# A change to a kernel

A Trainium2 kernel in raw Bass for eight cores. Each change is traced through the code before it is run; then its result is given, and at the end why.

## The inputs

From the reference program:

~~~python
kernel_name = 'mk_decoder_postln_d1_seqx_r8_95b9ea'
~~~

The reference program's inputs, by name, type and shape, before any split over the cores:

~~~text
x: float32 [16, 56, 256]
ctx_2048: float32 [16, 1500, 256]
mask_BxS2_ik0: int32 [16, 1500]
L0_attn_Wq: float32 [256, 256]
L0_attn_bq: float32 [256]
L0_attn_Wk: float32 [256, 128]
L0_attn_bk: float32 [128]
L0_attn_Wv: float32 [256, 128]
L0_attn_bv: float32 [128]
L0_attn_Wo: float32 [256, 256]
L0_attn_bo: float32 [256]
L0_attn_Wr: float32 [256, 16]
L0_attn_br: float32 [16]
L0_xattn_Wq: float32 [256, 256]
L0_xattn_bq: float32 [256]
L0_xattn_Wk: float32 [256, 256]
L0_xattn_bk: float32 [256]
L0_xattn_Wv: float32 [256, 256]
L0_xattn_bv: float32 [256]
L0_xattn_Wo: float32 [256, 256]
L0_xattn_bo: float32 [256]
L0_xattn_ln_gamma: float32 [256]
L0_xattn_ln_beta: float32 [256]
L0_xattn_residual_scale: float32 []
L0_ffn_weight_up: float32 [1024, 256]
L0_ffn_weight_down: float32 [256, 1024]
L0_ffn_norm_weight: float32 [256]
L0_ffn_gamma: float32 [256]
~~~

## The kernel

This version passes the check below. Parts that the changes do not touch are left out, as marked.

~~~python
from contextlib import ExitStack
import numpy as np
import concourse.bass as bass
from concourse import mybir
F32 = mybir.dt.float32
F32R = mybir.dt.float32r
BF16 = mybir.dt.bfloat16
I32 = mybir.dt.int32
ALU = mybir.AluOpType
ACT = mybir.ActivationFunctionType
AX = mybir.AxisListType
CORES = 8
BATCH, SEQ, D = 16, 56, 256
B = BATCH // CORES
CTX = 1500
NH, HD = 16, 16
NKV = 8
HID = 1024
SLOT = 64
KD = D // 128
HB = HID // 128
HG = 4
HN = HID // HG
CT = 125
NT = CTX // CT
NCH = 3
CH = CTX // NCH
TPC = NT // NCH
CHUNKS = B * NCH
PIECES = 2 + TPC
PAIR = 2 * SEQ
HQ = 4 * SEQ
CYCLES = B * NT // 2
RING = 4
PR = 4
CR = 3
CS = 4
WP = 4
HC = CH // 2
BEFORE = 18
LATE = (1, 1, 2, 2, 1, 1, 2, 2, 1, 1, 2, 2)
DOWN_MAGNITUDES = (0, 1, 1, 2)
FIRST_LATE = 3
LOWS = {4: 2, 5: 6}
SUMS_AT = 3
TERNARY_AT = (4, 5, 5, 6, 6, 9, 9, 10)
FINISH_AT = (7, 8)
LATE_ROWS_AT = 3
GAIN_AT = 8
WARM_FIRST, WARM_LOAD, WARM_OUT, WARM_NORM = 14, 6, 3, 23
SCALE = float(HD) ** -0.5
CLIP = 50.0
EXP_MAX = float(np.exp(np.float64(CLIP)))
EXP_MIN = float(np.exp(np.float64(-CLIP)))
NEG = -1e30
MAGIC = 1.5 * 2.0 ** 23
QB = 127.0
R_BV1, R_BO1 = 384, 512
R_BO2, R_LNG, R_LNB, R_NW, R_FG, R_LATE = 0, 256, 512, 768, 1024, 1280
K_ID, K_DH, K_COS, K_SIN = 0, 128, 144, 160
C_BQ2, C_BK2, C_BV2, C_BR, C_RS = 176, 178, 180, 182, 183
C_HALF, C_BQ2H = 184, 186
K_ALL = 188
F_QK, F_ALL = KD * 128, KD * 512
H_ALL = KD * D + KD * HC
def spread(ap, axis, n):
    ap = ap.unsqueeze(axis)
    shape = list(ap.shape)
    shape[axis] = n
    return ap.to_broadcast(shape)
def build(nc, x, first, consts, values_0, ctx_0b, w_k, w_v1, ctx_in, mask, w_o, w_q2, w_o2, w_up, w_down,
          rows_early, rows_late, out):
    with ExitStack() as ctx:
        def sb(name, shape, dt=F32):
            return ctx.enter_context(nc.sbuf_tensor(name, shape, dt))
        def sem(name):
            return ctx.enter_context(nc.semaphore(name))
        SC = ctx.enter_context(nc.psum_tensor("SC", [128, 3, 2, 512], F32))
        A = [ctx.enter_context(nc.psum_tensor(f"A{i}", [128, 512], F32)) for i in range(2)]
        W = [SC[:, 2, i, :] for i in range(2)]
        ring = [W[0], W[1], A[0], A[1]]
        S = [SC[:, i // 2, i % 2, :] for i in range(4)]
        S4 = SC[:, 0:2, :, :].rearrange("p s a n -> p (s a) n")
        consts_sb = sb("consts_sb", [128, KD * 32 + K_ALL])
        w1r = consts_sb[:, 0:KD * 32].rearrange("p (k n) -> p k n", k=KD)
        kc = consts_sb[:, KD * 32:KD * 32 + K_ALL]
        ident = kc[:, K_ID:K_ID + 128]
        d2 = kc[:, C_HALF:C_HALF + 2]
        dh = kc[0:SLOT, K_DH:K_DH + 16]
        rl = sb("rl", [128, R_LATE])
        sgam, lng_rs = (rl[:, r:r + D] for r in (R_FG, R_LNG))
        ones = sb("ones", [128, 128])
# ... lines 93 to 107 left out
        nbr = sb("nbr", [128, 1])
# ... lines 109 to 117 left out
        chi = sb("chi", [128, CS, 2, KD, HC], F32R)
        clo = sb("clo", [128, CS, 2, KD, HC], F32R)
        kst = [sb(f"kst{b}", [128, KD, CTX]) for b in range(B)]
        v2 = [sb(f"v2_{b}", [128, NT, NH // 2, 4, HD]) for b in range(B)]
        with ExitStack() as lent:
            def early(name, shape, dt=F32):
                return lent.enter_context(nc.sbuf_tensor(name, shape, dt))
            first_sb = early("first_sb", [128, F_ALL])
            half0 = early("half0", [128, H_ALL])
            half1 = early("half1", [128, KD, HC])
            wk_raw = early("wk_raw", [128, KD * D])
            wv1 = early("wv1", [128, KD, 128])
            brow = early("brow", [1, R_BO1])
            wo = early("wo", [128, KD, D])
            wq2 = early("wq2", [128, KD, D])
# ... lines 133 to 142 left out
            pT = early("pT", [128, NKV, 128])
            oT = rcos[:, 0:D].rearrange("p (k n) -> p k n", k=KD)
            x1T = qkr[:, 0:D].rearrange("p (k n) -> p k n", k=KD)
            er = early("er", [SLOT, SLOT])
            sg = [early(f"sg{i}", [SLOT, SEQ + 4]) for i in range(3)]
            m8 = early("m8", [SLOT, 8])
            negm = early("negm", [SLOT, SEQ], BF16)
# ... lines 150 to 160 left out
        xTt = first_sb[:, 0:F_QK].rearrange("p (k n) -> p k n", k=KD)
        w1 = first_sb[:, F_QK:F_ALL].rearrange("p (k n) -> p k n", k=KD)
        wv_raw = half0[:, 0:KD * D]
        c0_raw = [half0[:, KD * D:H_ALL].rearrange("p (k n) -> p k n", k=KD), half1[:, :, :]]
# ... lines 165 to 167 left out
        P = [sb(f"P{i}", [CT, NH * SEQ]) for i in range(PR)]
# ... lines 169 to 186 left out
        first_in = sem("first_in")
        consts_in = sem("consts_in")
        brow_in = sem("brow_in")
        wv1_in = sem("wv1_in")
        wk_in = sem("wk_in")
        re_in = sem("re_in")
        x_in = sem("x_in")
# ... lines 194 to 203 left out
        set_ones = sem("set_ones")
# ... lines 205 to 220 left out
        qk_ready = sem("qk_ready")
        route_ready = sem("route_ready")
        v1_ready = sem("v1_ready")
# ... lines 224 to 226 left out
        er_ready = sem("er_ready")
        sig_steps = sem("sig_steps")
        negm_ready = sem("negm_ready")
        sel_ready = sem("sel_ready")
        vbd_ready = [sem(f"vbd_ready{j}") for j in range(2)]
        qT_ready = sem("qT_ready")
        kT_ready = sem("kT_ready")
        qT_copied = sem("qT_copied")
# ... lines 235 to 238 left out
        s1_sub = sem("s1_sub")
# ... lines 240 to 261 left out
        chi0_ready = [sem(f"chi0_ready{h}") for h in range(2)]
        chi_ready = sem("chi_ready")
        chi_late_ready = sem("chi_late_ready")
        clo0_ready = [sem(f"clo0_ready{h}") for h in range(2)]
# ... lines 266 to 296 left out
        VALUES = range(2, PIECES)
        ORDER = [(n, r) for n in range(CHUNKS) for r in ((*VALUES, 0, 1) if n < 2 else (0, 1, *VALUES))]
        RINGS = [i % RING if i < BEFORE else i % 2 for i in range(len(ORDER))]
        def between(c):
            return BEFORE + sum(LATE[:c]), BEFORE + sum(LATE[:c + 1])
        def chunk_in(n):
            return c_in[(n - 1) % CR], 16 * ((n - 1) // CR) + 16
        def high_made(n):
            return (chi_ready, n) if n < FIRST_LATE else (chi_late_ready, n - FIRST_LATE + 1)
        def raw(n):
            return craw[:, (n - 1) % CR, :, :, :]
        def bank_of(i):
            return ring[RINGS[i]]
        def last_piece(ring_bank, end):
            return max((j for j in range(end) if RINGS[j] == ring_bank), default=None)
        def k_count(i):
            return sum(r < 2 for _, r in ORDER[:i + 1])
        def v_count(i):
            return sum(r >= 2 for _, r in ORDER[:i + 1])
        def hT_group(part, g):
            n = HB // HG
            return hT[part][:, n * g:n * g + n, :].rearrange("p k n -> p (k n)")
        def steps_at(c, cycles):
            return [step for step, cycle in enumerate(cycles) if cycle == c]
        def ternary_part(i, part):
            n = KD * HID // WP
            return (up_raw, down_raw)[i], slice(n * part, n * part + n)
        def at(n, r):
            return ORDER.index((n, r))
        def chunk_end(n):
            return max(at(n, r) for r in range(PIECES)) + 1
        block = ctx.enter_context(nc.Block())
        @block.sync
        def _(sp):
            def chunk(n):
                if n > CR:
                    sp.wait_ge(clo_ready, n - CR)
                sp.dma_start(raw(n), ctx_in[n - 1, :, :, :, :]).then_inc(c_in[(n - 1) % CR], 16)
            sp.dma_start(first_sb[:, :], first).then_inc(first_in, 16)
            sp.dma_start(consts_sb[:, :], consts).then_inc(consts_in, 16)
            sp.dma_start(half0[:, :], values_0).then_inc(half_in[0], 16)
            sp.dma_start(half1[:, :, :], ctx_0b).then_inc(half_in[1], 16)
            sp.dma_start(wk_raw[:, :], w_k).then_inc(wk_in, 16)
            chunk(1)
            sp.dma_start(wv1[:, :, :], w_v1).then_inc(wv1_in, 16)
            chunk(2)
            sp.dma_start(wo[:, :, :], w_o).then_inc(wo_in, 16)
            sp.dma_start(xt[:, :], x).then_inc(x_in, 16)
            sp.dma_start(re[:, :], rows_early[R_BO1:R_BO1 + D].partition_broadcast(128)).then_inc(re_in, 16)
            chunk(3)
            sp.dma_start(wq2[:, :, :], w_q2).then_inc(wq2_in, 16)
            sp.dma_start(mski[:, :], mask).then_inc(mask_in, 16)
            sp.dma_start(up_raw[:, :], w_up).then_inc(up_in, 16)
            sp.dma_start(down_raw[:, :], w_down).then_inc(down_in, 16)
            chunk(4)
            sp.dma_start(rl[:, :], rows_late.partition_broadcast(128)).then_inc(rl_in, 16)
            sp.dma_start(wo2[:, :, :], w_o2).then_inc(wo2_in, 16)
            chunk(5)
            sp.wait_ge(y3_ready, 1)
            sp.dma_start(out[0, :, :], y3[0:SEQ, :]).then_inc(y_out, 16)
            sp.wait_ge(y_out, 16 * B)
        @block.tensor
        def _(te):
            def queries_keys():
                te.wait_ge(first_in, 16)
                for k in range(KD):
                    te.matmul(S[2][:, 0:384], xTt[:, k, :], w1[:, k, :], start=k == 0, stop=False)
                te.wait_ge(set_ones, 1)
                te.wait_ge(brow_in, 16)
                te.matmul(S[2][:, 0:384], ones[0:1, :], brow[0:1, 0:384], start=False, stop=True).then_inc(qk_ready, 1)
            def route():
                te.wait_ge(consts_in, 16)
                for b in range(B):
                    for k in range(KD):
                        mm = te.matmul(S[3][32 * b:32 * b + 32, 0:SLOT], w1r[:, k, :],
                                       xTt[:, k, SLOT * b:SLOT * b + SLOT], start=k == 0, stop=k == KD - 1)
                mm.then_inc(route_ready, 1)
            def turn_queries_keys():
                te.wait_ge(roped, 1)
                for j in range(2):
                    mm = te.transpose(S[0][:, 128 * j:128 * j + 128], qkr[:, 128 * j:128 * j + 128], ident)
                mm.then_inc(qT_ready, 1)
                te.transpose(S[1][:, 0:128], qkr[:, 256:384], ident).then_inc(kT_ready, 1)
            def self_scores():
                te.wait_ge(qT_copied, 1)
                te.wait_ge(kbd_ready, 1)
                te.wait_ge(er_ready, 1)
                for j in range(2):
                    for b in range(B):
                        for rg in range(4):
                            rows_g = slice(32 * rg, 32 * rg + 32)
                            mm = te.matmul(S[rg][SLOT * b:SLOT * b + SLOT, PAIR * j:PAIR * j + PAIR],
                                           qT[rows_g, j, SLOT * b:SLOT * b + SLOT], kbd[rows_g, b, :, :],
                                           start=j == 0, stop=False)
                mm.then_inc(s1_dots, 1)
            def masks():
                te.wait_ge(s1_dots, 1)
                te.wait_ge(sel_ready, 1)
                te.wait_ge(negm_ready, 1)
                for j in range(2):
                    for rg in range(4):
                        for e in range(2):
                            for b in range(B):
                                rows_b = slice(32 * b, 32 * b + 32)
                                c = PAIR * j + SEQ * e
                                mm = te.matmul(S[rg][SLOT * b:SLOT * b + SLOT, c:c + SEQ],
                                               sel[rows_b, 4 * rg + 2 * j + e, :], negm[rows_b, :],
                                               start=False, stop=j == e == 1)
                mm.then_inc(s1_ready, 1)
            def self_values():
                te.wait_ge(wv1_in, 16)
                te.wait_ge(s1_sub, 2)
                for b in range(B):
                    for k in range(KD + 1):
                        for j in range(2):
                            o = S[3 - j][SLOT * j:SLOT * j + SLOT, 128 * b:128 * b + 128]
                            if k < KD:
                                te.matmul(o, xTt[:, k, SLOT * b:SLOT * b + SLOT], wv1[:, k, :], start=k == 0, stop=False)
                            else:
                                mm = te.matmul(o, ones[0:1, 0:SLOT], brow[0:1, R_BV1:R_BO1], start=False, stop=True)
                mm.then_inc(v1_ready, 1)
            def turn_exponentials():
                te.wait_ge(p1_exp, 2)
                for g in range(NKV):
                    mm = te.transpose(S[g // 4][:, 128 * (g % 4):128 * (g % 4) + 128],
                                      pe[:, 128 * g:128 * g + 128], ident)
                    if g % 4 == 3:
                        mm.then_inc(pT_ready, 1)
            def self_products():
                for j in range(2):
                    te.wait_ge(vbd_ready[j], 1)
                te.wait_ge(pTa_copied, 1)
                te.wait_ge(pTb_copied, 1)
                for g in range(NKV):
                    for b in range(B):
                        c = 128 * (g // 4) + SLOT * b
                        mm = te.matmul(S[0][32 * (g % 4):32 * (g % 4) + 32, c:c + SLOT], vbd[:, b, g, :],
                                       pT[:, g, SLOT * b:SLOT * b + SLOT], start=True, stop=True)
                mm.then_inc(oT_ready, 1)
            def turn_reciprocals():
                te.wait_ge(p1_wide, 1)
                for h in range(2):
                    mm = te.matmul(S[2][:, 128 * h:128 * h + 128], st_wide[:, 128 * h:128 * h + 128], ident, start=True, stop=True)
                mm.then_inc(recT_ready, 1)
            def self_project():
                te.wait_ge(wo_in, 16)
                te.wait_ge(oT_copied, 1)
                for k in range(KD):
                    mm = te.matmul(S[1][:, 0:D], oT[:, k, :], wo[:, k, :], start=k == 0, stop=k == KD - 1)
                mm.then_inc(o1_ready, 1)
            def turn_rows():
                te.wait_ge(y1_normed, 1)
                for j in range(KD):
                    mm = te.transpose(S[2][:, 128 * j:128 * j + 128], x1[:, 128 * j:128 * j + 128], ident)
                mm.then_inc(x1T_ready, 1)
            def cross_queries():
                te.wait_ge(wq2_in, 16)
                te.wait_ge(x1T_copied, 1)
                for j in range(KD):
                    for k in range(KD):
                        mm = te.matmul(S[3 - 3 * j][:, 0:128], wq2[:, k, 128 * j:128 * j + 128],
                                       x1T[:, k, :], start=k == 0, stop=k == KD - 1)
                    mm.then_inc(q2_ready, 1)
            products = ((0, 0), (1, 0), (0, 1))
            def bank_free(ring_bank, end=len(ORDER)):
                before = last_piece(ring_bank, end)
                if before is not None:
                    if ORDER[before][1] < 2:
                        te.wait_ge(k_ready, k_count(before))
                    else:
                        te.wait_ge(v_ready, v_count(before))
# ... lines 468 to 501 left out
            def parts(first, last, steps):
                for s in steps:
                    for i in range(first, last):
                        product(i, s)
            def pieces(first, last):
                for i in range(first, last):
                    parts(i, i + 1, range(3))
            def scores(c):
                b, i = divmod(2 * c, NT)
                if i % TPC == 0:
                    te.wait_ge(k_ready, max(k_count(at(b * NCH + i // TPC, r)) for r in range(2)))
                if c == 0:
                    for k in range(KD):
                        te.wait_ge(qbd_ready[k], 2)
                else:
                    te.wait_ge(p2_exp, 2 * c)
                for h in range(2):
                    for r in range(KD):
                        for rg in range(4):
                            rows_g = slice(32 * rg, 32 * rg + 32)
                            n = HQ * h + PAIR * r
                            mm = te.matmul(S[rg][0:CT, n:n + PAIR], kst[b][rows_g, r, CT * (i + h):CT * (i + h) + CT],
                                           qbd[rows_g, b, r, :, :], start=h == r == 0, stop=h == r == 1)
                mm.then_inc(s2_ready, 1)
# ... lines 526 to 547 left out
            def out_bias():
                te.wait_ge(rl_in, 16)
                te.wait_ge(wo2_in, 16)
                te.wait_ge(num_steps, 2)
                te.matmul(A[0][:, 0:D], ones[0:1, :], rl[0:1, R_BO2:R_BO2 + D], start=True, stop=False)
                for k in range(KD):
                    te.matmul(A[0][:, 0:D], spread(kc[:, C_BV2 + k], 1, 128), wo2[:, k, :], start=False, stop=False)
            def out_project():
                te.wait_ge(num_steps, 3)
                for k in range(KD):
                    te.wait_ge(o2_ready, k + 1)
                    mm = te.matmul(A[0][:, 0:D], o2T[:, k, :], wo2[:, k, :], start=False, stop=k == KD - 1)
                mm.then_inc(d3_ready, 1)
            def keep_warm(bank, n):
                for _ in range(n):
                    te.matmul(bank[:, 0:512], warm_w[:, :], spread(warm_w[:, :], 1, 4), start=True, stop=True)
            te.wait_ge(set_warm, 1)
            keep_warm(S[0], WARM_FIRST)
            queries_keys()
            route()
            keep_warm(S[0], WARM_LOAD)
            parts(0, 2, (0,))
            turn_queries_keys()
            parts(2, 4, (0,))
            parts(0, 4, (1,))
            self_scores()
            parts(0, 2, (2,))
            parts(4, 6, (0,))
            parts(2, 4, (2,))
            masks()
            parts(4, 6, (1, 2))
            parts(6, 8, range(3))
            self_values()
            turn_exponentials()
            parts(8, 10, range(2))
            self_products()
            turn_reciprocals()
            parts(8, 10, (2,))
            pieces(10, 11)
            self_project()
            pieces(11, 14)
            turn_rows()
            pieces(14, 16)
            cross_queries()
            pieces(16, BEFORE)
            for c in range(CYCLES):
                scores(c)
                if c > 0:
# ... lines 596 to 598 left out
                if c == SUMS_AT:
                    bank_free(3)
                    te.wait_ge(w_abs, 2 * WP)
                    te.matmul(A[1][:, 0:2 * WP], ones[:, :], wsum[:, :, :].rearrange("p i w -> p (i w)"),
                              start=True, stop=True).then_inc(w_sums, 1)
            weigh(B * NT - 2)
            weigh(B * NT - 1)
# ... lines 606 to 619 left out
            def turn(g):
                te.wait_ge(h_ready, g + 1)
                for k in range(HN // 128):
                    mm = te.transpose(turned[g][:, 128 * k:128 * k + 128], th[:, HN * g + 128 * k:HN * g + 128 * k + 128],
                                      ident)
                mm.then_inc(hT_ready, 1)
            def down(g, part):
                te.wait_ge((hThi_ready, hTlo_ready)[part], g + 1)
                for k in range(HB // HG * g, HB // HG * (g + 1)):
                    mm = te.matmul(W[1][:, 0:D], hT[part][:, k, :], wdn[:, k, :],
                                   start=part == 0 and k == 0, stop=part == 1 and k == HB - 1)
                return mm
# ... lines 632 to 641 left out
        def _(se):
            def split_weights(i):
                hi, r = ((wv[0], wv_raw), (wk[0], wk_raw[:, :]))[i]
                se.wait_ge((half_in[0], wk_in)[i], 16)
                se.copy(hi[:, :, :].rearrange("p k n -> p (k n)"), r).then_inc(whi_ready, 1)
            def self_values(j):
                rows_j = slice(SLOT * j, SLOT * j + SLOT)
                se.wait_ge(set_zero, 4)
                se.wait_ge(v1_ready, 1)
                se.copy(vbd[rows_j, :, :, HD * j:HD * j + HD].rearrange("p b g d -> p (b g) d"),
                        S[3 - j][rows_j, 0:D].rearrange("p (h d) -> p h d", d=HD)).then_inc(vbd_ready[j], 1)
            def take_piece(i):
                n, r = ORDER[i]
                b, c = divmod(n, NCH)
                bank = bank_of(i)
                se.wait_ge(piece_ready, i + 1)
                if r < 2:
                    se.activation(kst[b][:, r, CH * c:CH * c + CH], bank[:, 0:CH], ACT.Identity,
                                  bias=kc[:, C_BK2 + r:C_BK2 + r + 1]).then_inc(k_ready, 1)
                else:
                    se.copy(v2[b][0:CT, TPC * c + r - 2, :, 0:4:3, :],
                            bank[0:CT, 0:D].rearrange("p (g e d) -> p g e d", e=2, d=HD)).then_inc(v_ready, 1)
            def take_pieces(first, last):
                for i in range(first, last):
                    take_piece(i)
            def split_high(n):
                arrived, count = chunk_in(n)
                se.wait_ge(arrived, count)
                se.copy(chi[:, n % CS, :, :, :], raw(n)).then_inc(chi_ready, 1)
            def magnitudes(part):
                n = KD * HID // WP
                cols = slice(n * part, n * part + n)
                se.wait_ge(up_in, 16)
                se.activation(wup[:, :, :].rearrange("p k n -> p (k n)")[:, cols], up_raw[:, cols], ACT.Abs,
                              accum_out=wsum[:, 0, part:part + 1]).then_inc(w_abs, 1)
            def self_exponentials(j):
                se.wait_ge(s1_sub, j + 1)
                se.activation(pe4[:, :, j, :], pe4[:, :, j, :], ACT.Exp, scale=SCALE).then_inc(p1_exp, 1)
            def exponentials(t):
                se.wait_ge(s2_ready, t // 2 + 1)
                if t >= PR:
                    se.wait_ge(pv_done, t - PR + 1)
                n = HQ * (t % 2)
                o = P[t % PR][:, :].rearrange("p (g n) -> p g n", g=4)
                for g in (slice(0, 2), slice(2, 4)) if t == B * NT - 1 else (slice(0, 4),):
                    se.activation(o[:, g, :], S4[0:CT, g, n:n + HQ], ACT.Exp, bias=mbias[:, t:t + 1],
                                  scale=mscale[:, t:t + 1]).then_inc(p2_exp, 1)
            se.dma_start(brow[:, :], rows_early[0:R_BO1].partition_broadcast(1)).then_inc(brow_in, 16)
            se.wait_ge(set_ones, 2)
            se.activation(table[:, :], neg_half[:, :], ACT.Exp)
            se.wait_ge(set_cols, 1)
            se.wait_ge(route_ready, 1)
            se.activation(er[:, :], S[3][0:SLOT, 0:SLOT], ACT.Exp, bias=nbr[0:SLOT, :], scale=-1.0).then_inc(er_ready, 1)
            split_weights(0)
            se.wait_ge(half_in[1], 16)
            se.copy(chi[:, 0, 1, :, :], c0_raw[1]).then_inc(chi0_ready[1], 1)
            se.wait_ge(qT_ready, 1)
            se.copy(qT[:, :, :].rearrange("p j n -> p (j n)"), S[0][:, 0:256]).then_inc(qT_copied, 1)
            split_weights(1)
            split_high(1)
            take_pieces(0, 4)
            split_high(2)
            self_exponentials(0)
            take_pieces(4, 5)
            self_exponentials(1)
            take_pieces(5, 6)
            self_values(1)
            for h, copied in enumerate((pTa_copied, pTb_copied)):
                se.wait_ge(pT_ready, h + 1)
                se.copy(pT[:, 4 * h:4 * h + 4, :].rearrange("p g n -> p (g n)"), S[h]).then_inc(copied, 1)
            take_pieces(6, 8)
            se.wait_ge(recT_ready, 1)
            se.copy(recT[:, :], S[2][:, 0:D]).then_inc(recT_copied, 1)
            take_pieces(8, 10)
            take_pieces(10, 11)
            for part in range(2):
                magnitudes(part)
            take_pieces(11, 13)
            magnitudes(2)
            take_pieces(13, 14)
            se.wait_ge(x1T_ready, 1)
            se.copy(x1T[:, :, :].rearrange("p j n -> p (j n)"), S[2][:, 0:256]).then_inc(x1T_copied, 1)
            magnitudes(3)
            take_pieces(14, 16)
            src = S[0][:, 0:128].rearrange("p (b q) -> p b q", b=B)[:, :, 0:SEQ]
            se.wait_ge(q2_ready, 2)
            for e in range(2):
                se.activation(qbd[:, :, 1, e, :], src, ACT.Identity, bias=kc[:, C_BQ2H + e:C_BQ2H + e + 1],
                              scale=kc[:, C_HALF + e:C_HALF + e + 1]).then_inc(qbd_ready[1], 1)
            take_pieces(16, BEFORE)
            se.wait_ge(set_mask, 2)
            for c in range(CYCLES):
                exponentials(2 * c)
# ... lines 735 to 742 left out
            se.wait_ge(xqT_ready, 1)
            se.activation(xqT[:, 0, :], W[0][:, 0:128], ACT.Identity, bias=neg_magic[:, :]).then_inc(xqT_copied[0], 1)
            se.wait_ge(s5_ready, 1)
            for g in range(HG):
                se.wait_ge(up_ready, g + 1)
                se.activation(th[:, HN * g:HN * g + HN], S[g][:, 0:HN], ACT.Tanh, scale=s5).then_inc(tanh_ready, 1)
            for g in range(HG):
                se.wait_ge(hT_ready, g + 1)
# ... lines 751 to 754 left out
        def _(ge):
            ge.memset(ones[:, :], 1.0).then_inc(set_ones, 1)
            ge.memset(neg_half[:, :], -0.5).then_inc(set_ones, 1)
            ge.memset(neg_magic[:, :], -MAGIC).then_inc(set_ones, 1)
            ge.memset(half[:, :], 0.5).then_inc(set_ones, 1)
            for b in range(B):
                ge.memset(v2[b][:, :, :, 1:3, :], 1.0).then_inc(set_den, 1)
            def weights_low(i):
                hi, lo, r = ((wv[0], wv[1], wv_raw), (wk[0], wk[1], wk_raw[:, :]))[i]
                ge.wait_ge(whi_ready, i + 1)
                ge.tensor_tensor(lo[:, :, :].rearrange("p k n -> p (k n)"), r,
                                 hi[:, :, :].rearrange("p k n -> p (k n)").bitcast(F32), ALU.subtract)\
                  .then_inc(wlo_ready, 1)
            ge.wait_ge(consts_in, 16)
            ge.tensor_copy(sel[:, :, :], spread(dh, 2, SLOT)).then_inc(sel_ready, 1)
            ge.wait_ge(half_in[0], 16)
            ge.tensor_copy(chi[:, 0, 0, :, :], c0_raw[0]).then_inc(chi0_ready[0], 1)
            weights_low(0)
            ge.wait_ge(chi0_ready[1], 1)
            ge.tensor_tensor(clo[:, 0, 1, :, :], c0_raw[1], chi[:, 0, 1, :, :].bitcast(F32), ALU.subtract)\
              .then_inc(clo0_ready[1], 1)
            weights_low(1)
            ge.wait_ge(x_in, 16)
            ge.wait_ge(re_in, 16)
            ge.wait_ge(s1_sub, 2)
            ge.tensor_tensor(xb[:, :], xt[:, :], re[:, :], ALU.add).then_inc(xb_ready, 1)
            ge.wait_ge(set_ones, 2)
            ge.wait_ge(y1_eps, 1)
            ge.tensor_tensor(rstd1[:, :], eps1[:, :], neg_half[:, :], ALU.pow).then_inc(y1_rstd, 1)
            def late_high(n):
                arrived, count = chunk_in(n)
                ge.wait_ge(arrived, count)
                if n >= CS:
                    ge.wait_ge(piece_ready, chunk_end(n - CS))
                ge.tensor_copy(chi[:, n % CS, :, :, :], raw(n)).then_inc(chi_late_ready, 1)
            ge.wait_ge(y1_normed, 1)
            for n in range(FIRST_LATE, CHUNKS):
                late_high(n)
            for o, of, power, s in ((rstd, eps, neg_half, 1), (root, eps, half, 2), (scale3, eps, neg_half, 2),
                                    (rstd3, eps3, neg_half, 3), (rstd, eps, neg_half, 4)):
                ge.wait_ge(eps_ready, s)
                ge.tensor_tensor(o, of, power[:, :], ALU.pow).then_inc(pow_done, 1)
        @block.vector
        def _(ve):
            heads = "p (h d) -> p h d"
            def split_low(n):
                ve.wait_ge(*high_made(n))
                if n >= CS:
                    ve.wait_ge(piece_ready, chunk_end(n - CS))
                ve.tensor_tensor(clo[:, n % CS, :, :, :], raw(n),
                                 chi[:, n % CS, :, :, :].bitcast(F32), ALU.subtract).then_inc(clo_ready, 1)
            def down_magnitudes(part):
                ve.wait_ge(down_in, 16)
                _, cols = ternary_part(1, part)
                ve.tensor_reduce(wsum[:, 1, part:part + 1], down_raw[:, cols], AX.X, ALU.add,
                                 apply_absolute_value=True).then_inc(w_abs, 1)
            sig = [0]
            def sig_step(ins):
                sig[0] += 1
                ins.then_inc(sig_steps, 1)
            def sig_wait():
                ve.wait_ge(sig_steps, sig[0])
            def route(part):
                if part == 0:
                    ve.wait_ge(er_ready, 1)
                    sig_step(ve.tensor_scalar(er[:, :], er[:, :], 1.0, None, ALU.add))
                    sig_wait()
                    sig_step(ve.reciprocal(sg[0][:, 0:SEQ], er[:, 0:SEQ]))
                elif part <= 4:
                    now, nxt = sg[0 if part == 1 else 1 + part % 2], sg[1 + (part - 1) % 2]
                    sig_wait()
                    sig_step(ve.max(m8[:, :], now[:, :]))
                    sig_wait()
                    sig_step(ve.match_replace(nxt[:, :], m8[:, :], now[:, :], -1.0))
                else:
                    sig_wait()
                    ve.tensor_scalar(negm[:, :], sg[2][:, 0:SEQ], 0.0, NEG, ALU.is_ge, ALU.mult).then_inc(negm_ready, 1)
            def ternary(step):
                i, part = divmod(step, WP)
                r, cols = ternary_part(i, part)
                o = (wup, wdn)[i][:, :, :].rearrange("p k n -> p (k n)")[:, cols]
                below = o if i == 0 else o.bitcast(F32)
                if step == 0:
                    ve.wait_ge(w_bounds, 2)
                ve.tensor_scalar(o, r[:, cols], wneg[:, i:i + 1], None, ALU.is_lt).then_inc(w_below, 1)
                ve.wait_ge(w_below, step + 1)
                ve.scalar_tensor_tensor(o, r[:, cols], wpos[:, i:i + 1], below, ALU.is_gt, ALU.subtract)\
                  .then_inc(w_ternary, 1)
            def queries():
                src = S[3][:, 0:128].rearrange("p (b q) -> p b q", b=B)[:, :, 0:SEQ]
                ve.wait_ge(q2_ready, 1)
                for e in range(2):
                    ve.tensor_scalar(qbd[:, :, 0, e, :], src, kc[:, C_BQ2:C_BQ2 + 1], kc[:, C_HALF + e:C_HALF + e + 1],
                                     ALU.add, ALU.mult).then_inc(qbd_ready[0], 1)
# ... lines 849 to 851 left out
            ve.memset(sg[0][:, SEQ:SEQ + 4], 2.0).then_inc(set_zero, 1)
            ve.memset(vbd[:, :, :, :], 0.0).then_inc(set_zero, 1)
            ve.wait_ge(consts_in, 16)
            ve.tensor_scalar(nbr[:, :], kc[:, C_BR:C_BR + 1], -1.0, None, ALU.mult).then_inc(set_cols, 1)
            ve.wait_ge(qk_ready, 1)
            q3 = S[2][:, 0:384].rearrange(heads, d=HD)
            r3 = qkr[:, :].rearrange(heads, d=HD)
# ... lines 859 to 864 left out
            ve.wait_ge(rope_sin, 2)
            ve.tensor_tensor(qkr[:, :], qkr[:, :], rcos[:, :], ALU.add).then_inc(roped, 1)
            route(0)
            ve.wait_ge(chi0_ready[0], 1)
            ve.tensor_tensor(clo[:, 0, 0, :, :], c0_raw[0], chi[:, 0, 0, :, :].bitcast(F32), ALU.subtract)\
              .then_inc(clo0_ready[0], 1)
            ve.wait_ge(kT_ready, 1)
            ve.tensor_tensor(kbd[:, :, :, :],
                             spread(S[1][:, 0:128].rearrange("p (b k) -> p b k", b=B)[:, :, 0:SEQ], 2, 2),
                             spread(spread(d2, 1, B), 3, SEQ), ALU.mult).then_inc(kbd_ready, 1)
            ve.wait_ge(set_zero, 3)
            for part in range(1, 6):
                route(part)
            split_low(1)
            for j in range(2):
                ve.wait_ge(s1_ready, 1)
                s3 = S4[:, :, PAIR * j:PAIR * j + PAIR].rearrange("p r (e k) -> p r e k", e=2)
                top = st_max[:, 8 * j:8 * j + 8].rearrange("p (r e) -> p r e", e=2)
                ve.tensor_reduce(top, s3, AX.X, ALU.max).then_inc(s1_max, 1)
                ve.wait_ge(s1_max, j + 1)
                ve.tensor_tensor(pe4[:, :, j, :].rearrange("p (r e) k -> p r e k", e=2), s3, spread(top, 3, SEQ),
                                 ALU.subtract).then_inc(s1_sub, 1)
            ve.wait_ge(p1_exp, 2)
            ve.tensor_reduce(st_sum[:, :], pe3, AX.X, ALU.add).then_inc(p1_sum, 1)
            ve.wait_ge(v1_ready, 1)
            ve.tensor_copy(vbd[0:SLOT, :, :, 0:HD].rearrange("p b g d -> p (b g) d"),
                           S[3][0:SLOT, 0:D].rearrange("p (h d) -> p h d", d=HD)).then_inc(vbd_ready[0], 1)
            ve.wait_ge(p1_sum, 1)
            ve.reciprocal(st_rec[:, :], st_sum[:, :]).then_inc(p1_rec, 1)
            ve.wait_ge(p1_rec, 1)
            ve.tensor_copy(st_wide[:, :].rearrange("p (h d) -> p h d", d=HD), spread(st_rec[:, :], 2, HD)).then_inc(p1_wide, 1)
            split_low(2)
            ve.wait_ge(oT_ready, 1)
# ... lines 898 to 900 left out
            ve.wait_ge(xb_ready, 1)
            ve.tensor_tensor(y1, S[1][:, 0:D], xb[:, :], ALU.add).then_inc(y1_ready, 1)
            ve.wait_ge(y1_ready, 1)
            ve.bn_stats(stats1[:, :], y1).then_inc(y1_stats, 1)
            ve.wait_ge(y1_stats, 1)
            ve.bn_aggr(mv1[:, :], stats1[:, :]).then_inc(y1_aggr, 1)
            ve.wait_ge(y1_aggr, 1)
            ve.tensor_scalar(eps1[:, :], mv1[:, 1:2], 1e-5, None, ALU.add).then_inc(y1_eps, 1)
            ve.wait_ge(mask_in, 16)
            ve.tensor_scalar(mbias[:, :], mski[:, :], 0.5, None, ALU.is_gt).then_inc(set_mask, 1)
# ... lines 911 to 919 left out
            def late_rows():
                ve.wait_ge(rl_in, 16)
                ve.wait_ge(set_cols, 2)
                ve.tensor_scalar(lng_rs, lng_rs, rs[:, :], None, ALU.mult).then_inc(gain_ready, 1)
                ve.tensor_tensor(rs2[:, :], rs[:, :], rs[:, :], ALU.mult).then_inc(gain_ready, 1)
                ve.wait_ge(y1_normed, 1)
                ve.tensor_tensor(x1b[:, :], x1[:, :], rl[:, R_LNB:R_LNB + D], ALU.add).then_inc(x1b_ready, 1)
# ... lines 927 to 1000 left out
            def step(ins):
                steps[0] += 1
                ins.then_inc(t_steps, 1)
            def wait_steps():
                ve.wait_ge(t_steps, steps[0])
# ... lines 1006 to 1066 left out
def kernel(**inputs):
# ... lines 1068 to 1070 left out
    def by_partition(w):
        return w.reshape(-1, 128, w.shape[1]).transpose(1, 0, 2)
    def flat(w):
        return by_partition(w).reshape(128, -1)
    order = np.concatenate([np.arange(HD) + HD * h for j in range(2) for h in range(j, NH, 2)])
    w_r = np.zeros((D, 32), np.float32)
    w_r[:, :NH] = a["L0_attn_Wr"]
    p = np.arange(128)[:, None]
    consts = np.zeros((128, K_ALL), np.float32)
# ... lines 1080 to 1084 left out
    for b in range(B):
        r = slice(SLOT * b, SLOT * b + SEQ)
        consts[r, K_COS:K_COS + HD] = np.tile(np.cos(freqs), 2)
# ... lines 1088 to 1095 left out
    consts[:, C_BQ2H:C_BQ2H + 2] = np.where(p // HD % 2 == np.arange(2), a["L0_xattn_bq"].reshape(2, 128).T[:, 1:2], 0)
    wq_k = by_partition(np.concatenate([a["L0_attn_Wq"][:, order], a["L0_attn_Wk"]], 1)).reshape(128, -1)
    shared = {
        "consts": np.concatenate([flat(w_r), consts], 1),
        "w_v1": by_partition(a["L0_attn_Wv"]),
        "w_k": flat(a["L0_xattn_Wk"].T),
        "w_o": by_partition(a["L0_attn_Wo"]),
        "w_q2": by_partition(a["L0_xattn_Wq"].T),
# ... lines 1104 to 1114 left out
    context = a["ctx_2048"].reshape(CORES, B, NCH, 2, HC, KD, 128).transpose(0, 1, 2, 6, 3, 5, 4)
    context = context.reshape(CORES, CHUNKS, 128, 2, KD, HC)
    mask = a["mask_BxS2_ik0"].reshape(CORES, B * NT, CT).transpose(0, 2, 1)
    names = ("x", "first", "consts", "values_0", "ctx_0b", "w_k", "w_v1", "ctx_in", "mask", "w_o", "w_q2", "w_o2", "w_up",
             "w_down", "rows_early", "rows_late")
    feeds = []
    for core in range(CORES):
        first = [by_partition(padded[core].T).reshape(128, -1), wq_k]
        values_0 = [flat(a["L0_xattn_Wv"].T), context[core, 0, :, 0].reshape(128, -1)]
# ... lines 1124 to 1128 left out
    args = [nc.dram_tensor(f"in_{k}", feeds[0][f"in_{k}"].shape, mybir.dt.from_np(feeds[0][f"in_{k}"].dtype),
                           kind="ExternalInput").ap() for k in names]
    out = nc.dram_tensor("out", (B, SEQ, D), F32, kind="ExternalOutput").ap()
# ... lines 1132 to 1135 left out
~~~

## The check

Each version is built for the chip and then run in the instruction-level simulator with its race detector on. The run must end, and the outputs must be finite and agree with the reference within bounds. A version can fail by a data race, a semaphore race, a deadlock, NaN or inf, wrong values, a read of memory that it has not written, or a refusal by the build. The simulator fills memory that was never written with NaN and refuses most reads of bytes that still belong to an earlier tile.

## Change 1, to the kernel above

~~~diff
--- before.py
+++ after.py
@@ -47,7 +47,7 @@
 FINISH_AT = (7, 8)
 LATE_ROWS_AT = 3
 GAIN_AT = 8
-WARM_FIRST, WARM_LOAD, WARM_OUT, WARM_NORM = 14, 6, 3, 23
+WARM_FIRST, WARM_BIAS, WARM_ROPE, WARM_TURN, WARM_OUT, WARM_NORM = 5, 2, 2, 3, 3, 23
 SCALE = float(HD) ** -0.5
 CLIP = 50.0
 EXP_MAX = float(np.exp(np.float64(CLIP)))
@@ -61,6 +61,8 @@
 C_BQ2, C_BK2, C_BV2, C_BR, C_RS = 176, 178, 180, 182, 183
 C_HALF, C_BQ2H = 184, 186
 K_ALL = 188
+L_K, L_V = KD * 32, KD * 32 + K_ALL
+L_ALL = L_V + KD * 128
 F_QK, F_ALL = KD * 128, KD * 512
 H_ALL = KD * D + KD * HC
 def spread(ap, axis, n):
@@ -68,7 +70,7 @@
     shape = list(ap.shape)
     shape[axis] = n
     return ap.to_broadcast(shape)
-def build(nc, x, first, consts, values_0, ctx_0b, w_k, w_v1, ctx_in, mask, w_o, w_q2, w_o2, w_up, w_down,
+def build(nc, x, first, consts, values_0, ctx_0b, w_k, ctx_in, mask, w_o, w_q2, w_o2, w_up, w_down,
           rows_early, rows_late, out):
     with ExitStack() as ctx:
         def sb(name, shape, dt=F32):
@@ -81,9 +83,10 @@
         ring = [W[0], W[1], A[0], A[1]]
         S = [SC[:, i // 2, i % 2, :] for i in range(4)]
         S4 = SC[:, 0:2, :, :].rearrange("p s a n -> p (s a) n")
-        consts_sb = sb("consts_sb", [128, KD * 32 + K_ALL])
-        w1r = consts_sb[:, 0:KD * 32].rearrange("p (k n) -> p k n", k=KD)
-        kc = consts_sb[:, KD * 32:KD * 32 + K_ALL]
+        consts_sb = sb("consts_sb", [128, L_ALL])
+        w1r = consts_sb[:, 0:L_K].rearrange("p (k n) -> p k n", k=KD)
+        kc = consts_sb[:, L_K:L_V]
+        wv1 = consts_sb[:, L_V:L_ALL].rearrange("p (k n) -> p k n", k=KD)
         ident = kc[:, K_ID:K_ID + 128]
         d2 = kc[:, C_HALF:C_HALF + 2]
         dh = kc[0:SLOT, K_DH:K_DH + 16]
@@ -126,7 +129,6 @@
             half0 = early("half0", [128, H_ALL])
             half1 = early("half1", [128, KD, HC])
             wk_raw = early("wk_raw", [128, KD * D])
-            wv1 = early("wv1", [128, KD, 128])
             brow = early("brow", [1, R_BO1])
             wo = early("wo", [128, KD, D])
             wq2 = early("wq2", [128, KD, D])
@@ -143,7 +145,7 @@
             pT = early("pT", [128, NKV, 128])
             oT = rcos[:, 0:D].rearrange("p (k n) -> p k n", k=KD)
             x1T = qkr[:, 0:D].rearrange("p (k n) -> p k n", k=KD)
-            er = early("er", [SLOT, SLOT])
+            er = S[0][0:SLOT, 256:256 + SLOT]
             sg = [early(f"sg{i}", [SLOT, SEQ + 4]) for i in range(3)]
             m8 = early("m8", [SLOT, 8])
             negm = early("negm", [SLOT, SEQ], BF16)
@@ -187,7 +189,6 @@
         first_in = sem("first_in")
         consts_in = sem("consts_in")
         brow_in = sem("brow_in")
-        wv1_in = sem("wv1_in")
         wk_in = sem("wk_in")
         re_in = sem("re_in")
         x_in = sem("x_in")
@@ -228,7 +229,7 @@
         sig_steps = sem("sig_steps")
         negm_ready = sem("negm_ready")
         sel_ready = sem("sel_ready")
-        vbd_ready = [sem(f"vbd_ready{j}") for j in range(2)]
+        vbd_ready = sem("vbd_ready")
         qT_ready = sem("qT_ready")
         kT_ready = sem("kT_ready")
         qT_copied = sem("qT_copied")
@@ -338,7 +339,6 @@
             sp.dma_start(half1[:, :, :], ctx_0b).then_inc(half_in[1], 16)
             sp.dma_start(wk_raw[:, :], w_k).then_inc(wk_in, 16)
             chunk(1)
-            sp.dma_start(wv1[:, :, :], w_v1).then_inc(wv1_in, 16)
             chunk(2)
             sp.dma_start(wo[:, :, :], w_o).then_inc(wo_in, 16)
             sp.dma_start(xt[:, :], x).then_inc(x_in, 16)
@@ -358,21 +358,24 @@
         @block.tensor
         def _(te):
             def queries_keys():
+                te.wait_ge(set_ones, 1)
+                te.wait_ge(brow_in, 16)
+                te.matmul(S[2][:, 0:384], ones[0:1, :], brow[0:1, 0:384], start=True, stop=False)
+                keep_warm(A[1], WARM_BIAS)
                 te.wait_ge(first_in, 16)
                 for k in range(KD):
-                    te.matmul(S[2][:, 0:384], xTt[:, k, :], w1[:, k, :], start=k == 0, stop=False)
-                te.wait_ge(set_ones, 1)
-                te.wait_ge(brow_in, 16)
-                te.matmul(S[2][:, 0:384], ones[0:1, :], brow[0:1, 0:384], start=False, stop=True).then_inc(qk_ready, 1)
+                    mm = te.matmul(S[2][:, 0:384], xTt[:, k, :], w1[:, k, :], start=False, stop=k == KD - 1)
+                mm.then_inc(qk_ready, 1)
             def route():
                 te.wait_ge(consts_in, 16)
                 for b in range(B):
                     for k in range(KD):
-                        mm = te.matmul(S[3][32 * b:32 * b + 32, 0:SLOT], w1r[:, k, :],
+                        mm = te.matmul(S[0][32 * b:32 * b + 32, 0:SLOT], w1r[:, k, :],
                                        xTt[:, k, SLOT * b:SLOT * b + SLOT], start=k == 0, stop=k == KD - 1)
                 mm.then_inc(route_ready, 1)
             def turn_queries_keys():
                 te.wait_ge(roped, 1)
+                te.wait_ge(er_ready, 1)
                 for j in range(2):
                     mm = te.transpose(S[0][:, 128 * j:128 * j + 128], qkr[:, 128 * j:128 * j + 128], ident)
                 mm.then_inc(qT_ready, 1)
@@ -380,7 +383,6 @@
             def self_scores():
                 te.wait_ge(qT_copied, 1)
                 te.wait_ge(kbd_ready, 1)
-                te.wait_ge(er_ready, 1)
                 for j in range(2):
                     for b in range(B):
                         for rg in range(4):
@@ -404,18 +406,17 @@
                                                start=False, stop=j == e == 1)
                 mm.then_inc(s1_ready, 1)
             def self_values():
-                te.wait_ge(wv1_in, 16)
-                te.wait_ge(s1_sub, 2)
                 for b in range(B):
                     for k in range(KD + 1):
                         for j in range(2):
-                            o = S[3 - j][SLOT * j:SLOT * j + SLOT, 128 * b:128 * b + 128]
+                            o = A[0][SLOT * j:SLOT * j + SLOT, 128 * b:128 * b + 128]
                             if k < KD:
                                 te.matmul(o, xTt[:, k, SLOT * b:SLOT * b + SLOT], wv1[:, k, :], start=k == 0, stop=False)
                             else:
                                 mm = te.matmul(o, ones[0:1, 0:SLOT], brow[0:1, R_BV1:R_BO1], start=False, stop=True)
                 mm.then_inc(v1_ready, 1)
             def turn_exponentials():
+                te.wait_ge(s1_sub, 2)
                 te.wait_ge(p1_exp, 2)
                 for g in range(NKV):
                     mm = te.transpose(S[g // 4][:, 128 * (g % 4):128 * (g % 4) + 128],
@@ -423,8 +424,6 @@
                     if g % 4 == 3:
                         mm.then_inc(pT_ready, 1)
             def self_products():
-                for j in range(2):
-                    te.wait_ge(vbd_ready[j], 1)
                 te.wait_ge(pTa_copied, 1)
                 te.wait_ge(pTb_copied, 1)
                 for g in range(NKV):
@@ -562,34 +561,34 @@
                 for _ in range(n):
                     te.matmul(bank[:, 0:512], warm_w[:, :], spread(warm_w[:, :], 1, 4), start=True, stop=True)
             te.wait_ge(set_warm, 1)
-            keep_warm(S[0], WARM_FIRST)
+            keep_warm(A[1], WARM_FIRST)
             queries_keys()
+            keep_warm(A[1], WARM_ROPE)
             route()
-            keep_warm(S[0], WARM_LOAD)
-            parts(0, 2, (0,))
+            self_values()
             turn_queries_keys()
-            parts(2, 4, (0,))
+            keep_warm(A[1], WARM_TURN)
+            self_scores()
+            te.wait_ge(vbd_ready, 2)
+            parts(0, 4, (0,))
             parts(0, 4, (1,))
-            self_scores()
-            parts(0, 2, (2,))
-            parts(4, 6, (0,))
-            parts(2, 4, (2,))
             masks()
-            parts(4, 6, (1, 2))
-            parts(6, 8, range(3))
-            self_values()
+            parts(0, 4, (2,))
+            parts(4, 6, range(3))
+            parts(6, 8, (0,))
             turn_exponentials()
-            parts(8, 10, range(2))
+            parts(6, 8, (1, 2))
+            parts(8, 10, (0,))
             self_products()
             turn_reciprocals()
-            parts(8, 10, (2,))
+            parts(8, 10, (1, 2))
             pieces(10, 11)
             self_project()
-            pieces(11, 14)
+            pieces(11, 13)
             turn_rows()
-            pieces(14, 16)
+            pieces(13, 15)
             cross_queries()
-            pieces(16, BEFORE)
+            pieces(15, BEFORE)
             for c in range(CYCLES):
                 scores(c)
                 if c > 0:
@@ -649,7 +648,7 @@
                 se.wait_ge(set_zero, 4)
                 se.wait_ge(v1_ready, 1)
                 se.copy(vbd[rows_j, :, :, HD * j:HD * j + HD].rearrange("p b g d -> p (b g) d"),
-                        S[3 - j][rows_j, 0:D].rearrange("p (h d) -> p h d", d=HD)).then_inc(vbd_ready[j], 1)
+                        A[0][rows_j, 0:D].rearrange("p (h d) -> p h d", d=HD)).then_inc(vbd_ready, 1)
             def take_piece(i):
                 n, r = ORDER[i]
                 b, c = divmod(n, NCH)
@@ -691,43 +690,44 @@
             se.activation(table[:, :], neg_half[:, :], ACT.Exp)
             se.wait_ge(set_cols, 1)
             se.wait_ge(route_ready, 1)
-            se.activation(er[:, :], S[3][0:SLOT, 0:SLOT], ACT.Exp, bias=nbr[0:SLOT, :], scale=-1.0).then_inc(er_ready, 1)
+            se.activation(er, S[0][0:SLOT, 0:SLOT], ACT.Exp, bias=nbr[0:SLOT, :], scale=-1.0).then_inc(er_ready, 1)
+            for j in range(2):
+                self_values(j)
+            se.wait_ge(qT_ready, 1)
+            se.copy(qT[:, :, :].rearrange("p j n -> p (j n)"), S[0][:, 0:256]).then_inc(qT_copied, 1)
             split_weights(0)
             se.wait_ge(half_in[1], 16)
             se.copy(chi[:, 0, 1, :, :], c0_raw[1]).then_inc(chi0_ready[1], 1)
-            se.wait_ge(qT_ready, 1)
-            se.copy(qT[:, :, :].rearrange("p j n -> p (j n)"), S[0][:, 0:256]).then_inc(qT_copied, 1)
             split_weights(1)
             split_high(1)
-            take_pieces(0, 4)
-            split_high(2)
+            take_pieces(0, 2)
             self_exponentials(0)
-            take_pieces(4, 5)
+            take_pieces(2, 4)
             self_exponentials(1)
-            take_pieces(5, 6)
-            self_values(1)
+            take_pieces(4, 6)
             for h, copied in enumerate((pTa_copied, pTb_copied)):
                 se.wait_ge(pT_ready, h + 1)
                 se.copy(pT[:, 4 * h:4 * h + 4, :].rearrange("p g n -> p (g n)"), S[h]).then_inc(copied, 1)
             take_pieces(6, 8)
+            split_high(2)
             se.wait_ge(recT_ready, 1)
             se.copy(recT[:, :], S[2][:, 0:D]).then_inc(recT_copied, 1)
             take_pieces(8, 10)
             take_pieces(10, 11)
-            for part in range(2):
-                magnitudes(part)
+            magnitudes(0)
             take_pieces(11, 13)
-            magnitudes(2)
-            take_pieces(13, 14)
+            magnitudes(1)
             se.wait_ge(x1T_ready, 1)
             se.copy(x1T[:, :, :].rearrange("p j n -> p (j n)"), S[2][:, 0:256]).then_inc(x1T_copied, 1)
-            magnitudes(3)
-            take_pieces(14, 16)
+            take_pieces(13, 15)
+            magnitudes(2)
             src = S[0][:, 0:128].rearrange("p (b q) -> p b q", b=B)[:, :, 0:SEQ]
             se.wait_ge(q2_ready, 2)
             for e in range(2):
                 se.activation(qbd[:, :, 1, e, :], src, ACT.Identity, bias=kc[:, C_BQ2H + e:C_BQ2H + e + 1],
                               scale=kc[:, C_HALF + e:C_HALF + e + 1]).then_inc(qbd_ready[1], 1)
+            take_pieces(15, 16)
+            magnitudes(3)
             take_pieces(16, BEFORE)
             se.wait_ge(set_mask, 2)
             for c in range(CYCLES):
@@ -817,7 +817,7 @@
             def route(part):
                 if part == 0:
                     ve.wait_ge(er_ready, 1)
-                    sig_step(ve.tensor_scalar(er[:, :], er[:, :], 1.0, None, ALU.add))
+                    sig_step(ve.tensor_scalar(er, er, 1.0, None, ALU.add))
                     sig_wait()
                     sig_step(ve.reciprocal(sg[0][:, 0:SEQ], er[:, 0:SEQ]))
                 elif part <= 4:
@@ -865,9 +865,6 @@
             ve.wait_ge(rope_sin, 2)
             ve.tensor_tensor(qkr[:, :], qkr[:, :], rcos[:, :], ALU.add).then_inc(roped, 1)
             route(0)
-            ve.wait_ge(chi0_ready[0], 1)
-            ve.tensor_tensor(clo[:, 0, 0, :, :], c0_raw[0], chi[:, 0, 0, :, :].bitcast(F32), ALU.subtract)\
-              .then_inc(clo0_ready[0], 1)
             ve.wait_ge(kT_ready, 1)
             ve.tensor_tensor(kbd[:, :, :, :],
                              spread(S[1][:, 0:128].rearrange("p (b k) -> p b k", b=B)[:, :, 0:SEQ], 2, 2),
@@ -875,7 +872,9 @@
             ve.wait_ge(set_zero, 3)
             for part in range(1, 6):
                 route(part)
-            split_low(1)
+            ve.wait_ge(chi0_ready[0], 1)
+            ve.tensor_tensor(clo[:, 0, 0, :, :], c0_raw[0], chi[:, 0, 0, :, :].bitcast(F32), ALU.subtract)\
+              .then_inc(clo0_ready[0], 1)
             for j in range(2):
                 ve.wait_ge(s1_ready, 1)
                 s3 = S4[:, :, PAIR * j:PAIR * j + PAIR].rearrange("p r (e k) -> p r e k", e=2)
@@ -884,11 +883,9 @@
                 ve.wait_ge(s1_max, j + 1)
                 ve.tensor_tensor(pe4[:, :, j, :].rearrange("p (r e) k -> p r e k", e=2), s3, spread(top, 3, SEQ),
                                  ALU.subtract).then_inc(s1_sub, 1)
+            split_low(1)
             ve.wait_ge(p1_exp, 2)
             ve.tensor_reduce(st_sum[:, :], pe3, AX.X, ALU.add).then_inc(p1_sum, 1)
-            ve.wait_ge(v1_ready, 1)
-            ve.tensor_copy(vbd[0:SLOT, :, :, 0:HD].rearrange("p b g d -> p (b g) d"),
-                           S[3][0:SLOT, 0:D].rearrange("p (h d) -> p h d", d=HD)).then_inc(vbd_ready[0], 1)
             ve.wait_ge(p1_sum, 1)
             ve.reciprocal(st_rec[:, :], st_sum[:, :]).then_inc(p1_rec, 1)
             ve.wait_ge(p1_rec, 1)
@@ -1096,8 +1093,7 @@
     consts[:, C_BQ2H:C_BQ2H + 2] = np.where(p // HD % 2 == np.arange(2), a["L0_xattn_bq"].reshape(2, 128).T[:, 1:2], 0)
     wq_k = by_partition(np.concatenate([a["L0_attn_Wq"][:, order], a["L0_attn_Wk"]], 1)).reshape(128, -1)
     shared = {
-        "consts": np.concatenate([flat(w_r), consts], 1),
-        "w_v1": by_partition(a["L0_attn_Wv"]),
+        "consts": np.concatenate([flat(w_r), consts, flat(a["L0_attn_Wv"])], 1),
         "w_k": flat(a["L0_xattn_Wk"].T),
         "w_o": by_partition(a["L0_attn_Wo"]),
         "w_q2": by_partition(a["L0_xattn_Wq"].T),
@@ -1115,7 +1111,7 @@
     context = a["ctx_2048"].reshape(CORES, B, NCH, 2, HC, KD, 128).transpose(0, 1, 2, 6, 3, 5, 4)
     context = context.reshape(CORES, CHUNKS, 128, 2, KD, HC)
     mask = a["mask_BxS2_ik0"].reshape(CORES, B * NT, CT).transpose(0, 2, 1)
-    names = ("x", "first", "consts", "values_0", "ctx_0b", "w_k", "w_v1", "ctx_in", "mask", "w_o", "w_q2", "w_o2", "w_up",
+    names = ("x", "first", "consts", "values_0", "ctx_0b", "w_k", "ctx_in", "mask", "w_o", "w_q2", "w_o2", "w_up",
              "w_down", "rows_early", "rows_late")
     feeds = []
     for core in range(CORES):
~~~

### Trace

1. The diff in order.
- Constants: warm counts replaced; `L_K`=64, `L_V`=64+188=252, `L_ALL`=252+256=508.
- `build`, DMA list, semaphores, names: `w_v1` and `wv1_in` removed; `wv1` becomes columns 252:508 of `consts_sb`.
- `er` moves from SBUF to `S[0][0:64, 256:320]` in PSUM.
- `vbd_ready` becomes one semaphore.
- PE: bias matmul first in `queries_keys`; warm-ups go to `A[1]`; `route` writes `S[0]`; `turn_queries_keys` gains `er_ready`; `self_values` goes to `A[0]`, early; `s1_sub` wait moves to `turn_exponentials`; pieces reordered.
- ACT: both `self_values(j)` now here; pieces, magnitudes and `split_high(2)` moved.
- DVE: `er` as a PSUM operand; the chunk 0 low half and `split_low(1)` later; its vbd copy removed.
- Host: Wv appended to `consts`.

2. Packed constants. `flat(w_r)` gives 2*32=64 columns, `consts` 188, `flat(Wv)` 2*128=256: 508, equal to `L_ALL`. The rearranged view takes k as the outer index, as `by_partition(w)...reshape` does. `wv1` is read in `self_values`, after `route` ran `te.wait_ge(consts_in, 16)` on the same queue. `flat` and the former `by_partition` carry the same data. Closed.

3. Space: persistent grows 256*4=1024 B; the early group loses 1024 B and 256 B for `er`. Small. Later buffers may land at other offsets over the early ones, but much of that list is left out and no conflict can be derived.

4. Is accumulation in `S[2]` intact? The bias matmul has start=True over 0:384, the two k matmuls add, the last stops. The two warm matmuls between hit `A[1]`, another bank, so they clear no bits in `S[2]`. `ones` and `brow` are waited for first; `first_in` precedes `xTt`. Closed.

5. `self_values` in `A[0]`: for b=0, j=0 writes partitions 0:64 and j=1 writes 64:128, columns 0:128. These are different quadrants, so each start clears only its own. At b=1, k=0 start clears bits over the bank's quadrants, but the b=0 groups have finished and keep their data. ACT waits `v1_ready` and `set_zero` 4, copies twice, `vbd_ready` reaches 2. PE's next `A[0]` write is piece 2 (ring index 2) in `parts(0, 4, (0,))`, behind `te.wait_ge(vbd_ready, 2)`. The same wait covers `self_products`. `A[1]` is touched only by PE until piece 3. Closed.

6. Does any new order deadlock? PE: route -> v1 -> waits `roped`, `er_ready`. ACT: `er`, both vbd copies, then `qT_ready`. DVE: rope, `route(0)` on `er_ready`, then `kT_ready`. PE's transposes need neither qT copy nor kbd. Then `self_scores` gets both. Pieces 0..3 need splits done by ACT and GpSimd, and `clo[:,0,0]`, which DVE now makes after `route(5)`, before `s1_ready`. No cycle.
Pieces 4,5 reuse banks 0,1: ACT has `take_pieces(0, 2)`. Pieces 6,7 reuse 2,3, taken after `self_exponentials(0)`, which needs `s1_sub` 1, itself after `masks`, issued earlier. `take_pieces(4, 6)` precedes the pT copies, and PE finished pieces 4,5 before `turn_exponentials`. Pieces 8,9 reuse banks of 4,5: taken.
Low half of chunk 1 comes after `s1_sub` 2, with no need of pieces 6,7. Low half of chunk 2 follows `p1_wide`; `split_high(2)` precedes the recT copy, both reachable. Piece 12 needs bank 0 from piece 8, taken before; 13 from 9; 14 from 10; 15 from 11, taken ahead of `x1T`; 16,17 from 12,13. `product` is left out, so its exact waits are not checked. The visible order closes.

7. Counts: `w_abs` still receives four ACT magnitudes. `vbd_ready` has increments from ACT only, in order, with one wait for 2. `er_ready` 1 serves PE and DVE. No ambiguous wait.

8. `er` as PSUM operand. ACT reads `S[0][0:64, 0:64]` and writes fp32 at 256:320, legal. DVE `tensor_scalar` has one PSUM input and fp32 output, legal; `reciprocal` reads PSUM and writes SBUF. The bytes 256:320 are disjoint from transposes 0:256 and scores 0:224. Bytes never collide.

9. Does anything separate the engines on bank `S[0]`? DVE order:
`ve.tensor_tensor(qkr..., rcos..., ALU.add).then_inc(roped, 1)`
`route(0)`: wait `er_ready`, `tensor_scalar(er, er, 1.0...)`, `sig_wait`, `reciprocal(sg[0]..., er[:, 0:SEQ])`.
PE order: `te.wait_ge(roped, 1)`, `te.wait_ge(er_ready, 1)`, two transposes into `S[0][:, 0:128]` and `S[0][:, 128:256]`.
Both PE waits can be met before DVE starts `route(0)`; it is DVE's next work after the increment that releases PE. PE never waits for `sig_steps`. So PE writes partitions 0..127 of bank `S[0]` while DVE reads and writes partitions 0..63 of that bank.

10. Could DVE be ordered by something else? DVE's next PE-dependent wait is `kT_ready`, after `route(0)`, so it does not hold it. PE's first wait that implies `route(0)` done is `kbd_ready` in `self_scores`, after the transposes. The new `er_ready` wait orders only ACT's exponential. The second pair is also open: ACT's `se.copy(qT..., S[0][:, 0:256])` waits only `qT_ready`, while DVE may be in the `reciprocal`. The Trainium skill's PSUM page says two engines on one bank and quadrant at once raise `PSUM_COLLISION`, different addresses and read pairs included. Before the change `er` lay in SBUF, so `route(0)` touched no bank. Nothing closes this.

11. Remaining places. `turn_exponentials` waits `s1_sub` 2 before overwriting `S[0]`, `S[1]`, so DVE's reads are done. `cross_queries` writes `S[3]` and `S[0]` after oT and x1T steps. ACT's read of route scores in `S[0]` is ordered by `er_ready`. The DVE-to-DVE step on `er` has `sig_wait`.

12. Weighing: layout, accumulation, visible piece waits and counts hold. The fault is `er` in bank `S[0]`, used by DVE while the transposes, released by DVE's preceding instruction, write that bank. The forecast is a data race of the bank-conflict kind, on nearly every schedule; the doubt is whether a detector going by bytes would flag disjoint columns.

Verdict before the run: it fails with a data race (chance of passing: 27 in 100).

### Result

The version failed with a data race.

~~~text
PsumBankConflict: PSUM bank conflict (core 0): PE WRITE(SC) and the earlier DVE WRITE(SC) both use PSUM bank 0, partitions 0-31, and nothing orders them: the earlier instruction is DVE instruction #11 and engine PE is only synchronized with DVE instructions through #10.
Prior Instruction I-1565 : DVE TensorScalarPtr wait:S[er_ready]>=1 out=[dt.float32@SC_set+256:[[3072, 64], [1, 64]]] in=[dt.float32@SC_set+256:[[3072, 64], [1, 64]], 1] op0=AluOpType.add reverse0=False op1=AluOpType.bypass reverse1=False apply_transpose=False is_tensor_scalar_addr=False is_scalar_tensor_tensor=False is_tensor_tensor_scan=False negate_second_output=False  update:S[sig_steps]++1
Current Instruction I-113 :  PE Matmult wait:S[er_ready]>=1 out=[dt.float32@SC_set:[[3072, 128], [1, 128]]] in=[dt.float32@consts_sb_set+64:[[508, 128], [1, 128]], dt.float32@qkr_set:[[384, 128], [1, 128]]] start_tensor_calc=True stop_tensor_calc=True is_transpose=True tile_size=(128, 128) tile_position=(0, 0) 
~~~

## Trying a fix

Steps 9 and 10 found this fault: DVE's I-1565 is `tensor_scalar` on `er`, PE's I-113 the first transpose, both in PSUM bank 0. `er_ready` and `roped` cover DVE only through #10. The transposes need `sig_steps` at 2, the `reciprocal` included.

~~~diff
--- before.py
+++ after.py
@@ -377,4 +377,5 @@
                 te.wait_ge(roped, 1)
                 te.wait_ge(er_ready, 1)
+                te.wait_ge(sig_steps, 2)
                 for j in range(2):
                     mm = te.transpose(S[0][:, 128 * j:128 * j + 128], qkr[:, 128 * j:128 * j + 128], ident)
~~~

Count 2 means both DVE instructions of `route(0)` are done, and ACT's `qT` copy follows through `qT_ready`. DVE itself waits for 2 before its third increment, so later ones do not race with the new wait. `route(0)` needs only `er_ready`, so no cycle arises. The risk left is a second fault in the reordered pieces, whose `product` is not printed, or in buffers moved by the new sizes. Chance of passing: 83 in 100.

The patched version passed the check.

The run confirms that waiting for both steps of `route(0)` cures the fault; it was not run on a chip. The patch gives up the overlap of `route(0)` with all three transposes, though the one into `S[1]` needs no such order and could go ahead of the wait. The `er_ready` wait is now implied. "`route(0)` needs only `er_ready`" is false: its `sig_wait()` also waits for its own first step.

## Why change 1 failed

The rule comes from the message and the Trainium skill's PSUM page: two engines must be ordered by bank and 32-partition quadrant, whatever the address. Before the change `er` lay in SBUF, so `route(0)` used no PSUM bank and the transposes could run beside it.

A chip would be harmed if the accesses overlapped: the PSUM page measures `PSUM_COLLISION`, wrong reads and mostly dropped VectorE writes, at disjoint columns too. This kernel on a chip: not run.

The trace in hindsight. Steps 9 and 10 decided it: `roped` is raised before `route(0)`, and `er_ready` belongs to ACT.

Step 8 is false in "Bytes never collide": `turn_exponentials` writes columns 0:512 of `S[0]`, over 256:320. That overlap is ordered, as step 11 says, by `s1_sub` 2.

The result settles the doubt of step 12: the detector goes by bank and partitions, so disjoint columns are flagged. The second pair of step 10, ACT's `qT` copy against DVE's `reciprocal`, was not reported. In the patched version it is ordered: the transposes wait for `sig_steps` 2, and the copy waits for `qT_ready` behind them.

Step 3 rested on left-out buffers and step 6 on the left-out `product`; the patched version passed without a change to either.

To carry over. When a scratch buffer moves from SBUF into a PSUM bank, list every instruction of other engines on that bank and quadrant, and require an order between it and each scratch access: one that comes after must be ordered behind the last scratch access, and the first scratch access must be ordered behind one that comes before. A semaphore raised by the same engine's preceding instruction, or by the instruction that filled the scratch, does not cover the scratch accesses that come after it.
